# A change to a kernel

A Trainium2 kernel in raw Bass. Each change is traced through the code before it is run; then its result is given, and at the end why.

## The inputs

From the reference program:

~~~python
kernel_name = 'mk_decoder_postln_d2_seqx_r4_4818c7'
~~~

The reference program's inputs, by name, type and shape:

~~~text
x: float32 [32, 128, 256]
ctx_1024: float32 [32, 128, 256]
L0_attn_Wg: float32 [256, 256]
L0_attn_bg: float32 [256]
L0_attn_Wv: float32 [256, 256]
L0_attn_bv: float32 [256]
L0_attn_Wo: float32 [256, 256]
L0_attn_bo: float32 [256]
L0_xattn_Wq: float32 [256, 256]
L0_xattn_bq: float32 [256]
L0_xattn_Wk: float32 [256, 256]
L0_xattn_bk: float32 [256]
L0_xattn_Wv: float32 [256, 256]
L0_xattn_bv: float32 [256]
L0_xattn_Wo: float32 [256, 256]
L0_xattn_bo: float32 [256]
L0_ffn_w_int8: int32 [256, 256]
L0_ffn_weight_scale: float32 []
L0_ffn_bias: float32 [256]
L1_attn_ln_w: float32 [256]
L1_attn_ln_b: float32 [256]
L1_attn_v_w: float32 [512, 256]
L1_attn_v_b: float32 [512]
L1_attn_mx_w: float32 [1152, 256]
L1_attn_mx_b: float32 [1152]
L1_attn_h_w: float32 [256, 512]
L1_attn_h_b: float32 [256]
L1_attn_qk_gamma: float32 [2, 128]
L1_attn_qk_beta: float32 [2, 128]
L1_attn_ema_delta: float32 [256, 16, 1]
L1_attn_ema_alpha: float32 [256, 16, 1]
L1_attn_ema_beta: float32 [256, 16, 1]
L1_attn_ema_gamma: float32 [256, 16]
L1_attn_ema_omega: float32 [256]
L1_attn_rb_alpha: float32 [1, 128]
L1_attn_rb_beta: float32 [1, 128]
L1_xattn_Wq: float32 [1024, 256]
L1_xattn_bq: float32 [1024]
L1_xattn_Wk: float32 [1024, 256]
L1_xattn_bk: float32 [1024]
L1_xattn_Wv: float32 [1024, 256]
L1_xattn_bv: float32 [1024]
L1_xattn_Wo: float32 [256, 1024]
L1_xattn_bo: float32 [256]
L1_ffn_router_w: float32 [8, 256]
L1_ffn_w1: float32 [8, 256, 1024]
L1_ffn_w2: float32 [8, 1024, 256]
~~~

## The kernel

This version passes the check below. Parts that the changes do not touch are left out, as marked.

~~~python
import math
from contextlib import ExitStack
import numpy as np
import concourse.bass as bass
from concourse import mybir
F32 = mybir.dt.float32
BF16 = mybir.dt.bfloat16
I32 = mybir.dt.int32
U32 = mybir.dt.uint32
ALU = mybir.AluOpType
ACT = mybir.ActivationFunctionType
AX = mybir.AxisListType
P = 128
B, S, D = 32, 128, 256
TILES = B * S // P
H = 16
HALF = H // 2
HD = D // H
LN_EPS = 1e-5
def pipeline(eng, rounds, unroll, steps, depth=2):
# ... lines 21 to 35 left out
def item_done(eng, sem, n, inc=1):
    eng.wait_ge(sem, (n + 1) * inc)
def slot_free(eng, sem, n, depth, inc=1):
    if type(n) is int and n < depth:
        return
    eng.wait_ge(sem, (n + (1 - depth)) * inc)
class Kit:
    def __init__(self, nc, stack, name):
        self.nc, self.stack, self.name, self.sems = nc, stack, name, []
    def sb(self, name, shape, dt=F32):
        return self.stack.enter_context(self.nc.sbuf_tensor(f"{self.name}_{name}", shape, dt))
    def ps(self, name, shape, dt=F32):
        return self.stack.enter_context(self.nc.psum_tensor(f"{self.name}_{name}", shape, dt))
    def sem(self, name):
        handle = self.stack.enter_context(self.nc.semaphore(f"{self.name}_{name}"))
        self.sems.append(handle.num)
        return handle
# ... lines 53 to 58 left out
            def _(sp):
                for first, last in zip(firsts, lasts):
                    sp.sem_clear(range(first, last + 1))
# ... lines 62 to 69 left out
def identity_f32(nc, pool, t, made):
    pool.memset(t[:, :], 0.0).then_inc(made, 1)
    pool.wait_ge(made, 1)
    pool.affine_select(out=t[:, :], in_=t[:, :], compare_op=ALU.not_equal, fill=1.0, base=0,
                       pattern=[[-1, P]], channel_multiplier=1).then_inc(made, 1)
def l0_attn(nc, x_in, wgv, bgv, att_out):
    with ExitStack() as stack:
        kit = Kit(nc, stack, "l0a")
# ... lines 78 to 82 left out
        ident = kit.sb("ident", [P, P])
# ... lines 84 to 87 left out
        kit = Kit(nc, stack, "l0ap")
# ... lines 89 to 91 left out
        xt = kit.sb("xt", [P, 2, D])
# ... lines 93 to 95 left out
        ps_t = [kit.ps(f"ps_t{u}", [P, D]) for u in range(2)]
        ps_gv = [kit.ps(f"ps_gv{u}", [P, 2 * D]) for u in range(2)]
        w_loaded, b_loaded, made = kit.sem("w_loaded"), kit.sem("b_loaded"), kit.sem("ident_made")
        x_loaded = [kit.sem(f"x_loaded{u}") for u in range(2)]
        xt_ready, xt_copied, gv_ready = kit.sem("xt_ready"), kit.sem("xt_copied"), kit.sem("gv_ready")
# ... lines 101 to 108 left out
                def load(k, u):
                    slot_free(sp, xt_ready, 2 * k + u, 2)
                    sp.dma_start(x[:, u, :], x_in[2 * k + u, :, :]).then_inc(x_loaded[u], 16)
# ... lines 112 to 135 left out
                def copy_xt(k, u):
                    n = 2 * k + u
                    item_done(act, xt_ready, n)
                    slot_free(act, gv_ready, n, 2)
                    act.activation(xt[:, u, :], ps_t[u][:, :], ACT.Copy).then_inc(xt_copied, 1)
# ... lines 141 to 180 left out
        kit = Kit(nc, stack, "l0ah")
# ... lines 182 to 364 left out
                def store(k, u):
                    item_done(sp, normalised, 2 * k + u)
                    sp.dma_start(att_out[k, :, u * P:(u + 1) * P], o[:, u, :, :].rearrange("p h d -> p (h d)")).then_inc(o_stored[u], 16)
# ... lines 368 to 373 left out
        self.stats = kit.sb("ln_stats", [P, 2, 6])
        self.mv = kit.sb("ln_mv", [P, 2, 2])
        self.ve = kit.sb("ln_ve", [P, 2, 1])
        self.rstd = kit.sb("ln_rstd", [P, 2, 1])
        self.half = kit.sb("ln_half", [P, 1])
        self.spare = kit.sb("ln_spare", [P, 1])
        self.eps = kit.sb("ln_eps", [P, 1])
        self.half_set = kit.sem("ln_half_set")
        self.stats_done, self.mv_done = kit.sem("ln_stats_done"), kit.sem("ln_mv_done")
        self.ve_done, self.rstd_done = kit.sem("ln_ve_done"), kit.sem("ln_rstd_done")
    def preset(self, pool):
        pool.memset(self.half[:, :], -0.5).then_inc(self.half_set, 1)
        pool.memset(self.eps[:, :], LN_EPS).then_inc(self.half_set, 1)
        pool.wait_ge(self.half_set, 2)
# ... lines 388 to 400 left out
    def apply(self, dve, out, r, n, u, normed):
        item_done(dve, self.rstd_done, n)
        dve.tensor_scalar(out, r, self.mv[:, u, 0:1], self.rstd[:, u, :], ALU.subtract, ALU.mult).then_inc(normed, 1)
# ... lines 404 to 407 left out
        kit = Kit(nc, stack, name)
        ident = kit.sb("ident", [P, P])
# ... lines 410 to 412 left out
        at = kit.sb("at", [P, 2, feats])
# ... lines 414 to 417 left out
        ps_t = [kit.ps(f"ps_t{u}", [P, feats]) for u in range(2)]
        ps_y = [kit.ps(f"ps_y{u}", [P, D]) for u in range(2)]
        w_loaded, b_loaded, made = kit.sem("w_loaded"), kit.sem("b_loaded"), kit.sem("ident_made")
        a_loaded = [kit.sem(f"a_loaded{u}") for u in range(2)]
        x_loaded = [kit.sem(f"x_loaded{u}") for u in range(2)]
        stored = [kit.sem(f"stored{u}") for u in range(2)]
        transposed, at_copied, projected = kit.sem("transposed"), kit.sem("at_copied"), kit.sem("projected")
        x_biased, residual_done, normed = kit.sem("x_biased"), kit.sem("residual_done"), kit.sem("normed")
        norm = NormSteps(kit)
# ... lines 427 to 466 left out
                def store(k, u):
                    n = 2 * k + u
                    item_done(act, normed, n)
                    act.dma_start(x_out[n, :, :], y[:, u, :]).then_inc(stored[u], 16)
# ... lines 471 to 483 left out
                def root(k, u):
                    norm.root(pool, 2 * k + u, u, normed)
# ... lines 486 to 496 left out
                def apply(k, u):
                    n = 2 * k + u
                    slot_free(dve, stored[u], k, 1, 16)
                    norm.apply(dve, y[:, u, :], r[:, u, :], n, u, normed)
# ... lines 501 to 504 left out
        kit = Kit(nc, stack, "l0x")
        ident = kit.sb("ident", [P, P])
# ... lines 507 to 522 left out
        ps_t = kit.ps("ps_t", [P, 4, P])
# ... lines 524 to 556 left out
                def load(k, b):
                    for c, src in enumerate((x_in, ctx)):
                        slot_free(sp, xct_ready, k, 2)
                        sp.dma_start(xc[:, b, c, :], src[k, :, :]).then_inc(xc_loaded[c][b], 16)
                def store(n, k, b, u):
                    item_done(sp, normalised, n)
                    sp.dma_start(att_out[k, :, u * P:(u + 1) * P],
                                 o[:, u, :, :].rearrange("p h d -> p (h d)")).then_inc(o_stored[u], 16)
# ... lines 565 to 690 left out
def l0_ffn(nc, x_in, w_int, w_scale, bias_row, x_out):
    magic = 1.5 * 2.0 ** 23
    with ExitStack() as stack:
        kit = Kit(nc, stack, "ffn")
        ident = kit.sb("ident", [P, P])
# ... lines 696 to 705 left out
        half = kit.sb("half", [P, 1])
        xs = kit.sb("xs", [P, 2, D])
# ... lines 708 to 711 left out
        ps_t = [kit.ps(f"ps_t{u}", [P, D], BF16) for u in range(2)]
        ps_y = [kit.ps(f"ps_y{u}", [P, D]) for u in range(2)]
# ... lines 714 to 719 left out
        x_loaded = [kit.sem(f"x_loaded{u}") for u in range(2)]
        stored = [kit.sem(f"stored{u}") for u in range(2)]
        norm = NormSteps(kit)
        with nc.Block() as block:
# ... lines 724 to 752 left out
                def root(k, u):
                    norm.root(pool, 2 * k + u, u, normed)
# ... lines 755 to 772 left out
                def store(k, u):
                    n = 2 * k + u
                    item_done(act, normed, n)
                    act.dma_start(x_out[n, :, :], y[:, u, :]).then_inc(stored[u], 16)
# ... lines 777 to 799 left out
            def _(dve):
# ... lines 801 to 836 left out
                def apply(k, u):
                    n = 2 * k + u
                    slot_free(dve, stored[u], k, 1, 16)
                    norm.apply(dve, y[:, u, :], r[:, u, :], n, u, normed)
                pipeline(dve, TILES // 2, 2, [(0, statistics), (2, residual), (0, quantise), (3, apply)])
        kit.clear_semaphores()
L, BM, Z, HV, NE = B, S, 128, 512, 16
BQ = P // L
def mega_norm(nc, x_in, ln_w, ln_b, xn_out):
    with ExitStack() as stack:
        kit = Kit(nc, stack, "mn")
# ... lines 848 to 852 left out
        wb_loaded, normed, scaled, shifted = (kit.sem(n) for n in ("wb_loaded", "normed", "scaled", "shifted"))
        x_loaded = [kit.sem(f"x_loaded{u}") for u in range(2)]
        stored = [kit.sem(f"stored{u}") for u in range(2)]
        norm = NormSteps(kit)
        with nc.Block() as block:
            @block.sync
            def _(sp):
                sp.dma_start(wb[:, 0, :], bcast(ln_w)).then_inc(wb_loaded, 16)
                sp.dma_start(wb[:, 1, :], bcast(ln_b)).then_inc(wb_loaded, 16)
                def load(k, u):
                    n = 2 * k + u
                    slot_free(sp, normed, n, 2)
                    sp.dma_start(x[:, u, :], x_in[n, :, :]).then_inc(x_loaded[u], 16)
                pipeline(sp, TILES // 2, 2, [(0, load)])
            @block.vector
            def _(dve):
                def statistics(k, u):
                    n = 2 * k + u
                    item_done(dve, x_loaded[u], k, 16)
                    norm.statistics(dve, x[:, u, :], n, u, normed)
                def apply(k, u):
                    n = 2 * k + u
                    slot_free(dve, scaled, n, 2)
                    norm.apply(dve, xh[:, u, :], x[:, u, :], n, u, normed)
                pipeline(dve, TILES // 2, 2, [(0, statistics), (1, apply)])
            @block.gpsimd
            def _(pool):
                norm.preset(pool)
                pool.wait_ge(wb_loaded, 32)
                def root(k, u):
                    norm.root(pool, 2 * k + u, u, normed)
# ... lines 884 to 893 left out
            def _(act):
                def store(k, u):
                    n = 2 * k + u
                    item_done(act, shifted, n)
                    act.dma_start(xn_out[n, :, :], y[:, u, :]).then_inc(stored[u], 16)
# ... lines 899 to 902 left out
def mega_conv(nc, xn, ema, gamma, omega, toep, mx_out):
    G, CH = 4, D // 4
    with ExitStack() as stack:
        kit = Kit(nc, stack, "mc")
# ... lines 907 to 912 left out
        lag = kit.sb("lag", [P, L])
# ... lines 914 to 919 left out
        xg = kit.sb("xg", [P, BM, CH])
        o = kit.sb("o", [P, BM, CH])
        ps = [kit.ps(f"ps{i}", [P, 4, BM]) for i in range(2)]
# ... lines 923 to 928 left out
        with nc.Block() as block:
# ... lines 930 to 951 left out
            def _(pool):
                pool.iota(lag[:, :], pattern=[[1, L]], base=0, channel_multiplier=0,
                          allow_small_or_imprecise_dtypes=True).then_inc(lag_set, 1)
                pool.memset(kp[:, :, 0:L - 1], 0.0).then_inc(pad_zeroed, 1)
                pool.memset(t[:, :, :], 0.0).then_inc(t_zeroed, 1)
# ... lines 957 to 1007 left out
def mega_attn(nc, x_in, xn_in, mx_in, m, x_out):
    with ExitStack() as stack:
        kit = Kit(nc, stack, "ma")
        ident = kit.sb("ident", [P, P])
# ... lines 1012 to 1029 left out
        xt = kit.sb("xt", [P, 2, 4, P])
# ... lines 1031 to 1041 left out
        ps_t = kit.ps("ps_t", [P, 4, P])
# ... lines 1043 to 1045 left out
        ps_h = kit.ps("ps_h", [P, HV])
# ... lines 1047 to 1060 left out
        x_loaded = [kit.sem(f"x_loaded{u}") for u in range(2)]
        stored = [kit.sem(f"stored{u}") for u in range(2)]
        norm = NormSteps(kit)
# ... lines 1064 to 1067 left out
        with nc.Block() as block:
            @block.sync
            def _(sp):
# ... lines 1071 to 1078 left out
                def load(k, u):
                    n = 2 * k + u
                    for c, src in enumerate((xn_in, mx_in)):
                        slot_free(sp, xt_ready, n, 2)
                        sp.dma_start(xin[:, u, c, :], tiles(src)[n, :, :, :]).then_inc(xin_loaded[c][u], 16)
                def load_x(k, u):
                    n = 2 * k + u
                    slot_free(sp, diff_done, n, 2)
                    slot_free(sp, x_doubled, n, 2)
                    sp.dma_start(x[:, u, :], tiles(x_in)[n, :, :, :]).then_inc(x_loaded[u], 16)
                def store(k, u):
                    n = 2 * k + u
                    item_done(sp, normed, n)
                    sp.dma_start(tiles(x_out)[n, :, :, :], y[:, u, :]).then_inc(stored[u], 16)
# ... lines 1093 to 1096 left out
            def _(pool):
# ... lines 1098 to 1109 left out
                def root(k, u):
                    norm.root(pool, 2 * k + u, u, normed)
                pipeline(pool, TILES // 2, 2, [(1, add_hb), (2, double_x), (2, root)])
            @block.scalar
            def _(act):
                def copy_xt(k, u):
# ... lines 1116 to 1145 left out
                def copy_et(k, u):
# ... lines 1147 to 1149 left out
                    act.activation(et[:, u, :], ps_e[:, :], ACT.Copy).then_inc(et_copied, 1)
# ... lines 1151 to 1158 left out
            def _(dve):
                dve.wait_ge(w_loaded, 13 * 16)
# ... lines 1161 to 1192 left out
                def gate(k, u):
# ... lines 1194 to 1216 left out
                def softmax_max(k, u):
# ... lines 1218 to 1222 left out
                    dve.tensor_reduce(st[:, u, 0:1], s[:, u, :], AX.X, ALU.max, negate=True).then_inc(maxed, 1)
# ... lines 1224 to 1236 left out
                def mix(k, u):
# ... lines 1238 to 1245 left out
                    dve.scalar_tensor_tensor(out=gx[:, u, :], in0=h2[:, u, :], scalar=0.5, in1=x[:, u, :],
                                             op0=ALU.mult, op1=ALU.subtract).then_inc(diff_done, 1)
# ... lines 1248 to 1259 left out
                def apply(k, u):
                    n = 2 * k + u
                    slot_free(dve, stored[u], k, 1, 16)
                    norm.apply(dve, y[:, u, :], r[:, u, :], n, u, normed)
# ... lines 1264 to 1266 left out
            def _(pe):
                pe.wait_ge(made, 2)
# ... lines 1269 to 1271 left out
                pe.wait_ge(w_loaded, 13 * 16)
# ... lines 1273 to 1280 left out
                def attend(k, u):
# ... lines 1282 to 1285 left out
                    pe.matmul(ps_h[:, :], et[:, u, :], v2[:, u, :], start=True, stop=True).then_inc(attended, 1)
# ... lines 1287 to 1298 left out
                def transpose_e(k, u):
# ... lines 1300 to 1302 left out
                    pe.transpose(ps_e[:, :], e[:, u, :], ident[:, :]).then_inc(e_transposed, 1)
# ... lines 1304 to 1323 left out
def l1_xattn(nc, x_in, ctx, w, att_out):
# ... lines 1325 to 1331 left out
    with ExitStack() as stack:
        kit = Kit(nc, stack, "l1x")
        ident = kit.sb("ident", [P, P])
# ... lines 1335 to 1347 left out
        ps_t = kit.ps("ps_t", [P, 4, P])
# ... lines 1349 to 1362 left out
        with nc.Block() as block:
            @block.gpsimd
            def _(pool):
                identity_f32(nc, pool, ident, made)
            @block.sync
            def _(sp):
# ... lines 1369 to 1373 left out
                def load(t, b):
                    for c, src in enumerate((x_in, ctx)):
                        slot_free(sp, xct_ready, t, 2)
                        sp.dma_start(xc[:, b, c, :], src[t, :, :]).then_inc(xc_loaded[c][b], 16)
                def store(n, t, b, j, s):
                    item_done(sp, normalised, n)
                    sp.dma_start(att_out[t, :, QF * j:QF * j + QF],
                                 o[:, s, :, :].rearrange("p h d -> p (h d)")).then_inc(o_stored[s], 16)
# ... lines 1382 to 1385 left out
            def _(pe):
                pe.wait_ge(made, 2)
# ... lines 1388 to 1424 left out
                def apply(n, t, b, j, s):
# ... lines 1426 to 1436 left out
            def _(act):
                def copy_xct(t, b):
                    item_done(act, xct_ready, t)
                    slot_free(act, v_projected, UNITS * t + UNITS - 1, 2 * UNITS)
                    act.activation(xct[:, b, :, :].rearrange("p a n -> p (a n)"),
                                   ps_t[:, :, :].rearrange("p a n -> p (a n)"), ACT.Copy).then_inc(xct_copied, 1)
# ... lines 1443 to 1446 left out
                def copy_et(n, t, b, j, s):
                    item_done(act, e_transposed, n)
                    slot_free(act, applied, n, 2)
                    act.activation(et[:, s, :, :], ps_e[:, :, :], ACT.Copy).then_inc(et_copied, 1)
                pipeline(act, rounds, 2 * UNITS, [(3, per_unit8(copy_et)), (0, per_tile8(copy_xct)), (2, per_unit8(exponentials))])
            @block.vector
            def _(dve):
                dve.memset(va[:, :, :, W:W + 1], 1.0).then_inc(ones_set, 1)
                dve.wait_ge(weights_loaded, 5 * 16)
                def add_bias(n, t, b, j, s):
                    item_done(dve, qk_projected, n)
                    slot_free(dve, scored, n, 2)
                    dve.tensor_tensor(qkt[:, s, :, :, :], ps_qk[s][:, :, :, :],
                                      b_qk[:, j, :, :].unsqueeze(3).to_broadcast([P, 2, 2, P]), ALU.add).then_inc(qk_biased, 1)
# ... lines 1461 to 1464 left out
                def shift(n, t, b, j, s):
                    item_done(dve, scored, n)
                    dve.tensor_reduce(st[:, s, 0, :], ps_s[:, :, 0:2, :], AX.X, ALU.max).then_inc(maxed, 1)
                    item_done(dve, maxed, n)
                    slot_free(dve, exped, n, 2)
                    dve.tensor_tensor(sx[:, s, :, :].rearrange("p (r g) j -> p r g j", g=2), ps_s[:, :, 0:2, :],
                                      st[:, s, 0, :].rearrange("p (r g) -> p r g", g=2).unsqueeze(3).to_broadcast([P, 2, 2, P]),
                                      ALU.subtract).then_inc(shifted, 1)
# ... lines 1473 to 1477 left out
                    slot_free(dve, o_stored[s], n // 2, 1, 16)
                    dve.tensor_tensor(o[:, s, :, :], po[:, :, 0:W], spread(st[:, s, 1, :], W), ALU.mult).then_inc(normalised, 1)
                pipeline(dve, rounds, 2 * UNITS, [(2, per_unit8(shift)), (1, per_unit8(add_bias)), (3, per_unit8(normalise))])
# ... lines 1481 to 1495 stand in the diff
        ident = kit.sb("ident", [P, P])
# ... lines 1497 to 1506 stand in the diff
        top = kit.sb("top", [P, 2, TILES])
        pick = kit.sb("pick", [P, TILES])
        gk = kit.sb("gk", [P, 5, TILES])
# ... lines 1510 to 1525 stand in the diff
                identity_f32(nc, pool, ident, made)
                pool.memset(ones[:, :], 1.0).then_inc(preset, 1)
# ... lines 1528 to 1590 stand in the diff
                    count[0] += 1
                    dve.wait_ge(step, count[0])
                def over_experts(a):
                    return a.unsqueeze(2).to_broadcast([P, TILES, EXPERTS])
# ... lines 1595 to 1612 left out
                then(dve.tensor_copy(run[0][:, :, :, :], ps_c[:, :, :, :]))
                shift, a = 1, 0
                while shift < TILES:
                    then(dve.tensor_copy(run[1 - a][:, :, 0:shift, :], run[a][:, :, 0:shift, :]))
# ... lines 1617 to 1730 stand in the diff
    l0_attn(nc, t["x"], t["wgv"], t["bgv"], att0)
    attention_output(nc, "l0ao", att0, t["wo0"], t["bo0"], t["x"], x1)
    att1 = nc.dram_tensor("att1", (TILES, P, D), F32, kind="Internal").ap()
    l0_xattn(nc, x1, t["ctx"], t["xwq"], t["xwk"], t["xwv"], t["xbq"], t["xbk"], t["xbv"], att1)
    attention_output(nc, "l0xo", att1, t["xwo"], t["xbo"], x1, x2)
    l0_ffn(nc, x2, t["fw"], t["fs"], t["fb"], x3)
    xn, mx = (nc.dram_tensor(n, (L, BM, D), F32, kind="Internal").ap() for n in ("xn", "mx"))
    toep = nc.dram_tensor("toep", (L, D, L), F32, kind="Internal").ap()
    mega_norm(nc, x3, t["mlnw"], t["mlnb"], xn)
    mega_conv(nc, xn, t["ema"], t["emag"], t["emao"], toep, mx)
    mega_attn(nc, x3, xn, mx, {k[1:]: v for k, v in t.items() if k[0] == "m"}, x4)
# ... lines 1742 to 1748 stand in the diff
    def a(name):
        return np.asarray(inputs[name])
    def padded(w):
        wide = np.zeros(w.shape[:-1] + (H, 32), w.dtype)
        wide[..., :HD] = w.reshape(w.shape[:-1] + (H, HD))
# ... lines 1754 to 1766 left out
    half = Z // 2
# ... lines 1768 to 1771 left out
    arrays |= {
# ... lines 1773 to 1779 left out
        "mzp": np.concatenate([mb[None, D:D + Z], a("L1_attn_qk_gamma"), a("L1_attn_qk_beta")]).T,
        "mrot": rot.astype(np.float32), "msame": same.astype(np.float32),
        "mab": np.stack([ab, np.roll(ab, half, axis=1)], axis=1).transpose(2, 0, 1),
    }
    bqk = np.stack([a("L1_xattn_bq"), a("L1_xattn_bk")]).reshape(2, 4, 2, P)
# ... lines 1785 to 1791 stand in the diff
    t = {k: nc.dram_tensor(f"in_{k}", v.shape, mybir.dt.from_np(v.dtype), kind="ExternalInput").ap()
         for k, v in arrays.items()}
    out = nc.dram_tensor("out_0", (B, S, D), F32, kind="ExternalOutput").ap()
# ... lines 1795 to 1797 left out
~~~

## The check

Each version is built for the chip and then run in the instruction-level simulator with its race detector on. The run must end, and the outputs must be finite and agree with the reference within bounds. A version can fail by a data race, a semaphore race, a deadlock, NaN or inf, wrong values, a read of memory that it has not written, or a refusal by the build. The simulator fills memory that was never written with NaN and refuses most reads of bytes that still belong to an earlier tile. The race detector takes semaphore waits and drains, with what follows from them, as order. Queue order serves between TensorE's matmuls and transposes, except in the row-tile case below; on another engine it does not order a compute instruction's write after an earlier compute instruction's read, whatever the distance. It also counts as data races, when nothing orders them, two engines on one PSUM bank and 32-partition quadrant, reads included; two matmuls from different row tiles of one tiling mode into one bank and quadrant; and two Pool instructions in which different Q7 cores both read or both write the same 16 partitions, the cores being counted from each operand's start partition. A wait on an engine's compute instruction covers its earlier compute instructions. Most reads of SBUF or PSUM bytes last written under another tensor's name are refused, padding included.

## Change 1, to the kernel above

~~~diff
--- before.py
+++ after.py
@@ -1481,15 +1481,18 @@
         kit.clear_semaphores()
 EXPERTS, FFN, TOPK = 8, 1024, 2
 CAPACITY = max(1, int(1.25 * (B * S) / EXPERTS * TOPK))
-def l1_moe(nc, x_in, router, w1, w2, x_out):
+def l1_moe(nc, x_in, router, w12, x_out):
+    xs = nc.dram_tensor("xs", (SLOTS, D), F32, kind="Internal").ap()
+    ys = nc.dram_tensor("ys", (SLOTS, D), F32, kind="Internal").ap()
     with ExitStack() as stack:
         kit = Kit(nc, stack, "moe")
         acc = kit.sb("acc", [P, TILES, D])
-        xt = kit.sb("xt", [P, 2, TILES, P])
-        gate = kit.sb("gate", [P, EXPERTS, TILES])
-        moe_route(nc, x_in, router, acc, xt, gate)
-        moe_experts(nc, w1, w2, acc, xt, gate, x_out)
-def moe_route(nc, x_in, router, acc, xt, gate):
+        gate = kit.sb("gate", [P, TOPK, TILES])
+        slot = kit.sb("slot", [P, TOPK, TILES], U32)
+        expert = kit.sb("expert", [P, GROUPS], I32)
+        moe_route(nc, x_in, router, acc, gate, slot, expert)
+        moe_experts(nc, w12, acc, gate, slot, expert, xs, ys, x_out)
+def moe_route(nc, x_in, router, acc, gate, slot, expert):
     N = TILES * EXPERTS
     with ExitStack() as stack:
         kit = Kit(nc, stack, "mr")
@@ -1497,10 +1500,21 @@
         ones = kit.sb("ones", [P, P])
         upto = kit.sb("upto", [P, P])
         rw = kit.sb("rw", [P, 2, EXPERTS])
-        xcur = kit.sb("xcur", [P, 2, D])
         xtc = kit.sb("xtc", [P, 2, D])
         lg = kit.sb("lg", [P, TILES, EXPERTS])
         prio = kit.sb("prio", [P, EXPERTS])
+        before = kit.sb("before", [P, EXPERTS, EXPERTS])
+        levels = kit.sb("levels", [P, EXPERTS, MAX_GROUPS])
+        over = kit.sb("over", [P, EXPERTS, MAX_GROUPS])
+        index = kit.sb("index", [P, GROUPS, EXPERTS])
+        ended = kit.sb("ended", [P, GROUPS, EXPERTS])
+        at = kit.sb("at", [P, GROUPS])
+        cnt = kit.sb("cnt", [P, EXPERTS])
+        grp = kit.sb("grp", [P, EXPERTS])
+        sums = kit.sb("sums", [P, EXPERTS, EXPERTS])
+        first = kit.sb("first", [P, EXPERTS])
+        end = kit.sb("end", [P, EXPERTS])
+        base = kit.sb("base", [P, 2, EXPERTS])
         big = kit.sb("big", [P, 2, TILES, EXPERTS])
         eq = kit.sb("eq", [P, TILES, EXPERTS])
         hot = kit.sb("hot", [P, 2, TILES, EXPERTS])
@@ -1510,16 +1524,18 @@
         run = [kit.sb(f"run{i}", [P, 2, TILES, EXPERTS]) for i in range(2)]
         pos = kit.sb("pos", [P, 2, TILES, EXPERTS])
         gg = kit.sb("gg", [P, 2, TILES, EXPERTS])
+        kept = kit.sb("kept", [P, 2, TILES])
+        sf = kit.sb("sf", [P, 2, TILES])
         ps_t = [kit.ps(f"ps_t{u}", [P, 2, P]) for u in range(2)]
         ps_l = [kit.ps(f"ps_l{u}", [P, 512]) for u in range(2)]
         ps_w = kit.ps("ps_w", [P, 2, TILES, EXPERTS])
         ps_c = kit.ps("ps_c", [P, 2, TILES, EXPERTS])
-        names = ("made", "preset", "cut", "w_loaded", "transposed", "xt_copied", "xt_kept", "routed", "lg_copied",
+        names = ("made", "preset", "cut", "w_loaded", "transposed", "xt_copied", "routed", "lg_copied",
                  "step", "exped", "counted")
-        (made, preset, cut, w_loaded, transposed, xt_copied, xt_kept, routed, lg_copied,
+        (made, preset, cut, w_loaded, transposed, xt_copied, routed, lg_copied,
          step, exped, counted) = (kit.sem(n) for n in names)
-        x_loaded = [kit.sem(f"x_loaded{u}") for u in range(2)]
-        acc_loaded = kit.sem("acc_loaded")
+        LOAD = 4
+        x_loaded = [kit.sem(f"x_loaded{i}") for i in range(TILES // LOAD)]
         with nc.Block() as block:
             @block.gpsimd
             def _(pool):
@@ -1528,63 +1544,63 @@
                 pool.memset(upto[:, :], 1.0).then_inc(preset, 1)
                 pool.iota(prio[:, :], pattern=[[-1, EXPERTS]], base=EXPERTS, channel_multiplier=0,
                           allow_small_or_imprecise_dtypes=True).then_inc(preset, 1)
-                pool.wait_ge(preset, 3)
+                pool.memset(before[:, :, :], 1.0).then_inc(preset, 1)
+                pool.iota(levels[:, :, :], pattern=[[0, EXPERTS], [GROUP, MAX_GROUPS]], base=0, channel_multiplier=0,
+                          allow_small_or_imprecise_dtypes=True).then_inc(preset, 1)
+                pool.iota(index[:, :, :], pattern=[[1, GROUPS], [0, EXPERTS]], base=0, channel_multiplier=0,
+                          allow_small_or_imprecise_dtypes=True).then_inc(preset, 1)
+                pool.wait_ge(preset, 6)
                 pool.affine_select(out=upto[:, :], in_=upto[:, :], compare_op=ALU.is_ge, fill=0.0, base=0,
                                    pattern=[[1, P]], channel_multiplier=-1).then_inc(cut, 1)
+                pool.affine_select(out=before[:, :, :], in_=before[:, :, :], compare_op=ALU.is_gt, fill=0.0, base=0,
+                                   pattern=[[1, EXPERTS], [-1, EXPERTS]], channel_multiplier=0).then_inc(cut, 1)
             @block.sync
             def _(sp):
                 sp.dma_start(rw[:, :, :], router.rearrange("(k p) n -> p k n", p=P)).then_inc(w_loaded, 16)
-                sp.dma_start(acc[:, :, :], x_in.rearrange("t p d -> p t d")).then_inc(acc_loaded, 16)
-                def load(k, u):
-                    n = 2 * k + u
-                    slot_free(sp, transposed, n, 2)
-                    sp.dma_start(xcur[:, u, :], x_in[n, :, :]).then_inc(x_loaded[u], 16)
-                pipeline(sp, TILES // 2, 2, [(0, load)])
-                sp.wait_ge(acc_loaded, 16)
+                for i in range(TILES // LOAD):
+                    sp.dma_start(acc[:, LOAD * i:LOAD * i + LOAD, :],
+                                 x_in[LOAD * i:LOAD * i + LOAD, :, :].rearrange("t p d -> p t d")).then_inc(x_loaded[i], 16)
             @block.tensor
             def _(pe):
                 pe.wait_ge(made, 2)
                 pe.wait_ge(w_loaded, 16)
-                def transposes(k, u):
-                    n = 2 * k + u
-                    item_done(pe, x_loaded[u], k, 16)
-                    slot_free(pe, xt_kept, n, 2)
+                def transposes(n):
+                    pe.wait_ge(x_loaded[n // LOAD], 16)
+                    slot_free(pe, xt_copied, n, 2)
                     for c in range(2):
-                        last = pe.transpose(ps_t[u][:, c, :], xcur[:, u, c * P:(c + 1) * P], ident[:, :])
+                        last = pe.transpose(ps_t[n % 2][:, c, :], acc[:, n, c * P:(c + 1) * P], ident[:, :])
                     last.then_inc(transposed, 1)
-                def logits(k, u):
-                    n = 2 * k + u
+                def logits(n):
                     item_done(pe, xt_copied, n)
                     slot_free(pe, lg_copied, n, 2)
                     for c in range(2):
-                        last = pe.matmul(ps_l[u][:, 0:EXPERTS], xtc[:, u, c * P:(c + 1) * P], rw[:, c, :], start=c == 0, stop=c == 1)
+                        last = pe.matmul(ps_l[n % 2][:, 0:EXPERTS], xtc[:, n % 2, c * P:(c + 1) * P], rw[:, c, :],
+                                         start=c == 0, stop=c == 1)
                     last.then_inc(routed, 1)
-                pipeline(pe, TILES // 2, 2, [(0, transposes), (1, logits)])
-                pe.wait_ge(cut, 1)
+                unrolled(TILES, [(0, transposes), (1, logits)])
+                pe.wait_ge(cut, 2)
                 pe.wait_ge(step, ONE_HOTS_DONE)
                 flat = hot[:, :, :, :].rearrange("p k t e -> p (k t e)")
                 pe.matmul(ps_w[:, :, :, :].rearrange("p k t e -> p (k t e)"), upto[:, :], flat, start=True, stop=True)
                 pe.matmul(ps_c[:, :, :, :].rearrange("p k t e -> p (k t e)"), ones[:, :], flat, start=True, stop=True).then_inc(counted, 1)
             @block.scalar
             def _(act):
-                def copy_xt(k, u):
-                    n = 2 * k + u
+                def copy_xt(n):
                     item_done(act, transposed, n)
                     slot_free(act, routed, n, 2)
-                    act.activation(xtc[:, u, :], ps_t[u][:, :, :].rearrange("p c t -> p (c t)"), ACT.Copy).then_inc(xt_copied, 1)
-                    act.activation(xt[:, :, n, :], ps_t[u][:, :, :], ACT.Copy).then_inc(xt_kept, 1)
-                pipeline(act, TILES // 2, 2, [(0, copy_xt)])
+                    act.activation(xtc[:, n % 2, :], ps_t[n % 2][:, :, :].rearrange("p c t -> p (c t)"), ACT.Copy).then_inc(xt_copied, 1)
+                unrolled(TILES, [(0, copy_xt)])
                 act.wait_ge(step, DIFF_DONE)
                 act.activation(gk[:, 1, :], gk[:, 0, :], ACT.Exp).then_inc(exped, 1)
             @block.vector
             def _(dve):
-                def copy_logits(k, u):
-                    n = 2 * k + u
+                def copy_logits(n):
                     item_done(dve, routed, n)
-                    dve.tensor_scalar(lg[:, n, :], ps_l[u][:, 0:EXPERTS], 1.0, None, ALU.mult).then_inc(lg_copied, 1)
-                pipeline(dve, TILES // 2, 2, [(0, copy_logits)])
+                    dve.tensor_scalar(lg[:, n, :], ps_l[n % 2][:, 0:EXPERTS], 1.0, None, ALU.mult).then_inc(lg_copied, 1)
+                unrolled(TILES, [(0, copy_logits)])
                 dve.wait_ge(lg_copied, TILES)
-                dve.wait_ge(preset, 3)
+                dve.wait_ge(preset, 6)
+                dve.wait_ge(cut, 2)
                 count = [0]
                 def then(ins):
                     ins.then_inc(step, 1)
@@ -1617,114 +1633,193 @@
                     then(dve.tensor_tensor(run[1 - a][:, :, shift:, :], run[a][:, :, shift:, :],
                                            run[a][:, :, 0:TILES - shift, :], ALU.add))
                     shift, a = 2 * shift, 1 - a
+                total = run[a][:, :, TILES - 1, :]
+                then(dve.tensor_tensor(cnt[:, :], total[:, 0, :], total[:, 1, :], ALU.add))
+                then(dve.tensor_tensor(over[:, :, :], cnt[:, :].unsqueeze(2).to_broadcast([P, EXPERTS, MAX_GROUPS]),
+                                       levels[:, :, :], ALU.is_gt))
+                then(dve.tensor_reduce(grp[:, :], over[:, :, :], AX.X, ALU.add))
+                then(dve.tensor_tensor(sums[:, :, :], grp[:, :].unsqueeze(1).to_broadcast([P, EXPERTS, EXPERTS]),
+                                       before[:, :, :], ALU.mult))
+                then(dve.tensor_reduce(first[:, :], sums[:, :, :], AX.X, ALU.add))
+                then(dve.tensor_tensor(end[:, :], first[:, :], grp[:, :], ALU.add))
+                then(dve.tensor_tensor(ended[:, :, :], index[:, :, :],
+                                       end[:, :].unsqueeze(1).to_broadcast([P, GROUPS, EXPERTS]), ALU.is_ge))
+                then(dve.tensor_reduce(at[:, :], ended[:, :, :], AX.X, ALU.add))
+                then(dve.tensor_scalar(expert[:, :], at[:, :], float(EXPERTS - 1), None, ALU.min))
                 then(dve.tensor_copy(pos[:, :, 0:1, :], ps_w[:, :, 0:1, :]))
                 then(dve.tensor_tensor(pos[:, :, 1:, :], ps_w[:, :, 1:, :], run[a][:, :, 0:TILES - 1, :], ALU.add))
                 then(dve.scalar_tensor_tensor(out=gg[:, :, :, :], in0=pos[:, :, :, :], scalar=float(CAPACITY), in1=hot[:, :, :, :],
                                               op0=ALU.is_le, op1=ALU.mult))
+                then(dve.tensor_reduce(kept[:, :, :], gg[:, :, :, :], AX.X, ALU.add))
+                then(dve.tensor_tensor(gate[:, :, :], kept[:, :, :], gk[:, 3:5, :], ALU.mult))
+                then(dve.tensor_scalar(base[:, 0, :], first[:, :], float(GROUP), -1.0, ALU.mult, ALU.add))
+                then(dve.tensor_tensor(base[:, 1, :], base[:, 0, :], total[:, 0, :], ALU.add))
                 for c in range(2):
-                    then(dve.tensor_tensor(pos[:, c, :, :], gg[:, c, :, :], over_experts(gk[:, 3 + c, :]), ALU.mult))
-                then(dve.tensor_tensor(gate[:, :, :].rearrange("p e t -> p t e"), pos[:, 0, :, :], pos[:, 1, :, :], ALU.add))
+                    then(dve.tensor_tensor(gg[:, c, :, :], pos[:, c, :, :], base[:, c, :].unsqueeze(1).to_broadcast([P, TILES, EXPERTS]), ALU.add))
+                then(dve.tensor_tensor(pos[:, :, :, :], gg[:, :, :, :], hot[:, :, :, :], ALU.mult))
+                then(dve.tensor_reduce(sf[:, :, :], pos[:, :, :, :], AX.X, ALU.add))
+                then(dve.tensor_copy(slot[:, :, :], sf[:, :, :]))
         kit.clear_semaphores()
 ONE_HOTS_DONE = 11
 DIFF_DONE = 12
-def moe_experts(nc, w1, w2, acc, xt, gate, x_out):
-    CT = 4
-    CHUNKS, FC = TILES // CT, FFN // P
+def moe_experts(nc, w12, acc, gate, slot, expert, xs, ys, x_out):
+    FC, Q, WB, HB, YB = FFN // P, GROUP // P, 3, 4, 4
+    W2 = 2 * FFN
     with ExitStack() as stack:
         kit = Kit(nc, stack, "me")
-        w1s = kit.sb("w1s", [P, 2, FFN])
-        w2s = kit.sb("w2s", [P, FC, D])
-        h = kit.sb("h", [P, 2, FC, CT * P])
-        y = kit.sb("y", [P, 2, D])
-        carrier = kit.sb("carrier", [P, 1])
-        ps_h = [kit.ps(f"ps_h{i}", [P, CT * P]) for i in range(4)]
-        ps_y = [kit.ps(f"ps_y{i}", [P, D]) for i in range(4)]
-        names = ("w1_loaded", "w2_loaded", "hidden", "gelued", "down", "added", "normed")
-        w1_loaded, w2_loaded, hidden, gelued, down, added, normed = (kit.sem(n) for n in names)
-        stored = [kit.sem(f"stored{u}") for u in range(2)]
-        norm = NormSteps(kit)
-        def item(f):
-            return lambda e, c: f(CHUNKS * e + c, e, c)
+        ident = kit.sb("ident", [P, P])
+        w = kit.sb("w", [P, WB, W2 + FC * D])
+        xg = kit.sb("xg", [P, 3, Q, D])
+        xt = kit.sb("xt", [P, 2, 2, GROUP])
+        h = kit.sb("h", [P, 2, FC, GROUP])
+        yo = kit.sb("yo", [P, 2, Q, D])
+        yg = kit.sb("yg", [P, 2 * YB, TOPK, D])
+        r1 = kit.sb("r1", [P, 2, D])
+        stats = kit.sb("stats", [P, TILES, 6])
+        mv = kit.sb("mv", [P, TILES, 2])
+        ve = kit.sb("ve", [P, TILES])
+        rstd = kit.sb("rstd", [P, TILES])
+        half = kit.sb("half", [P, YB])
+        eps = kit.sb("eps", [P, YB])
+        out = kit.sb("out", [P, YB, D])
+        ps_t = [kit.ps(f"ps_t{i}", [P, 2, GROUP]) for i in range(2)]
+        ps_h = [kit.ps(f"ps_h{i}", [P, 2, GROUP]) for i in range(HB)]
+        ps_y = [kit.ps(f"ps_y{i}", [P, 2 * D]) for i in range(Q)]
+        names = ("made", "half_set", "dispatched", "transposed", "xt_copied", "hidden", "gelued", "down", "y_copied",
+                 "first_added", "both_added", "stats_done", "mv_done", "ve_done", "rstd_done", "normed")
+        (made, half_set, dispatched, transposed, xt_copied, hidden, gelued, down, y_copied,
+         first_added, both_added, stats_done, mv_done, ve_done, rstd_done, normed) = (kit.sem(n) for n in names)
+        w_loaded = [kit.sem(f"w_loaded{i}") for i in range(WB)]
+        xg_loaded = [kit.sem(f"xg_loaded{i}") for i in range(3)]
+        yo_stored = [kit.sem(f"yo_stored{i}") for i in range(2)]
+        gathered = [kit.sem(f"gathered{i}") for i in range(2 * YB)]
+        stored = [kit.sem(f"stored{i}") for i in range(YB)]
         with nc.Block() as block:
+            @block.gpsimd
+            def _(pool):
+                for t in range(TILES):
+                    for k in range(TOPK):
+                        pool.indirect_dma_start(xs, bass.IndirectOffsetOnAxis(slot[:, k, t:t + 1], 0),
+                                                acc[:, t, :], None).then_inc(dispatched, 16)
+                identity_f32(nc, pool, ident, made)
+                pool.memset(half[:, :], -0.5).then_inc(half_set, 1)
+                pool.memset(eps[:, :], LN_EPS).then_inc(half_set, 1)
+                pool.wait_ge(half_set, 2)
+                for i in range(2):
+                    pool.wait_ge(yo_stored[i], 16 * ((GROUPS + 1 - i) // 2))
+                def gather(b):
+                    for t in range(YB * b, YB * b + YB):
+                        slot_free(pool, both_added, t, 2 * YB)
+                        for k in range(TOPK):
+                            pool.indirect_dma_start(yg[:, t % (2 * YB), k, :], None, ys,
+                                                    bass.IndirectOffsetOnAxis(slot[:, k, t:t + 1], 0)).then_inc(gathered[t % (2 * YB)], 16)
+                def root(b):
+                    at = slice(YB * b, YB * b + YB)
+                    pool.wait_ge(mv_done, YB * (b + 1))
+                    pool.tensor_tensor(ve[:, at], mv[:, at, 1], eps[:, :], ALU.add).then_inc(ve_done, 1)
+                    pool.wait_ge(ve_done, b + 1)
+                    pool.tensor_tensor(rstd[:, at], ve[:, at], half[:, :], ALU.pow).then_inc(rstd_done, 1)
+                unrolled(TILES // YB, [(0, gather), (1, root)])
             @block.sync
             def _(sp):
-                def load(e, c):
-                    if c:
-                        return
-                    slot_free(sp, hidden, e, 1, CHUNKS * FC)
-                    sp.dma_start(w1s[:, :, :], w1[e, :, :].rearrange("(k p) f -> p k f", p=P)).then_inc(w1_loaded, 16)
-                    slot_free(sp, down, e, 1, CHUNKS * CT)
-                    sp.dma_start(w2s[:, :, :], w2[e, :, :].rearrange("(k p) d -> p k d", p=P)).then_inc(w2_loaded, 16)
-                pipeline(sp, EXPERTS, CHUNKS, [(0, load)])
-                def store(k, u):
-                    item_done(sp, normed, 2 * k + u)
-                    sp.dma_start(x_out[2 * k + u, :, :], y[:, u, :]).then_inc(stored[u], 16)
-                pipeline(sp, TILES // 2, 2, [(0, store)])
-                for u in range(2):
-                    sp.wait_ge(stored[u], 16 * TILES // 2)
+                def load_w(j):
+                    slot_free(sp, down, j, WB, Q)
+                    e = sp.value_load(expert[0:1, j:j + 1], min_val=0, max_val=EXPERTS - 1)
+                    sp.dma_start(w[:, j % WB, :], w12[bass.ds(e, 1), :, :].rearrange("e p n -> (e p) n")).then_inc(w_loaded[j % WB], 16)
+                def load_x(j):
+                    if j == 0:
+                        sp.wait_ge(dispatched, 16 * TOPK * TILES)
+                    slot_free(sp, transposed, j, 3)
+                    sp.dma_start(xg[:, j % 3, :, :], xs[GROUP * j:GROUP * j + GROUP, :].rearrange("(q p) d -> p q d", p=P)
+                                 ).then_inc(xg_loaded[j % 3], 16)
+                def store_y(j):
+                    item_done(sp, y_copied, j, Q)
+                    sp.dma_start(ys[GROUP * j:GROUP * j + GROUP, :].rearrange("(q p) d -> p q d", p=P),
+                                 yo[:, j % 2, :, :]).then_inc(yo_stored[j % 2], 16)
+                unrolled(GROUPS, [(0, load_w), (0, load_x), (3, store_y)])
+                def store(t):
+                    item_done(sp, normed, t)
+                    sp.dma_start(x_out[t, :, :], out[:, t % YB, :]).then_inc(stored[t % YB], 16)
+                unrolled(TILES, [(0, store)])
+                for i in range(YB):
+                    sp.wait_ge(stored[i], 16 * TILES // YB)
             @block.tensor
             def _(pe):
-                def up(n, e, c):
-                    if c == 0:
-                        item_done(pe, w1_loaded, e, 16)
-                    for f in range(FC):
-                        if f < 4:
-                            slot_free(pe, gelued, FC * n + f, 4) if type(n) is int else pe.wait_ge(gelued, FC * n + f - 3)
-                        else:
-                            pe.wait_ge(gelued, FC * n + f - 3)
-                        for kk in range(2):
-                            last = pe.matmul(ps_h[f % 4][:, :], w1s[:, kk, f * P:(f + 1) * P],
-                                             xt[:, kk, CT * c:CT * c + CT, :], start=kk == 0, stop=kk == 1)
+                pe.wait_ge(made, 2)
+                def transposes(j):
+                    item_done(pe, xg_loaded[j % 3], j // 3, 16)
+                    slot_free(pe, xt_copied, j, 2)
+                    for q in range(Q):
+                        for c in range(2):
+                            last = pe.transpose(ps_t[j % 2][:, c, q * P:(q + 1) * P], xg[:, j % 3, q, c * P:(c + 1) * P], ident[:, :])
+                    last.then_inc(transposed, 1)
+                def up(j):
+                    item_done(pe, w_loaded[j % WB], j // WB, 16)
+                    item_done(pe, xt_copied, j)
+                    for i in range(FC // 2):
+                        slot_free(pe, gelued, FC // 2 * j + i, HB)
+                        for f in (2 * i, 2 * i + 1):
+                            for c in range(2):
+                                last = pe.matmul(ps_h[i % HB][:, f % 2, :], w[:, j % WB, FFN * c + f * P:FFN * c + f * P + P],
+                                                 xt[:, j % 2, c, :], start=c == 0, stop=c == 1)
                         last.then_inc(hidden, 1)
-                def down_(n, e, c):
-                    if c == 0:
-                        item_done(pe, w2_loaded, e, 16)
-                    pe.wait_ge(gelued, FC * n + FC)
-                    for q in range(CT):
-                        slot_free(pe, added, CT * n + q, 4)
+                def down_(j):
+                    pe.wait_ge(gelued, FC // 2 * (j + 1))
+                    for q in range(Q):
+                        slot_free(pe, y_copied, Q * j + q, Q)
                         for f in range(FC):
-                            last = pe.matmul(ps_y[q][:, :], h[:, c % 2, f, q * P:(q + 1) * P], w2s[:, f, :],
-                                             start=f == 0, stop=f == FC - 1)
+                            last = pe.matmul(ps_y[q][:, 0:D], h[:, j % 2, f, q * P:(q + 1) * P],
+                                             w[:, j % WB, W2 + D * f:W2 + D * f + D], start=f == 0, stop=f == FC - 1)
                         last.then_inc(down, 1)
-                pipeline(pe, EXPERTS, CHUNKS, [(0, item(up)), (1, item(down_))])
+                unrolled(GROUPS, [(0, transposes), (1, up), (2, down_)])
             @block.scalar
             def _(act):
-                def gelu(n, e, c):
-                    slot_free(act, down, CT * n + CT - 1, 2 * CT)
-                    for f in range(FC):
-                        act.wait_ge(hidden, FC * n + f + 1)
-                        act.activation(h[:, c % 2, f, :], ps_h[f % 4][:, :], ACT.Gelu).then_inc(gelued, 1)
-                pipeline(act, EXPERTS, CHUNKS, [(0, item(gelu))])
+                def gelu(j):
+                    slot_free(act, down, j, 2, Q)
+                    for i in range(FC // 2):
+                        item_done(act, hidden, FC // 2 * j + i)
+                        act.activation(h[:, j % 2, 2 * i:2 * i + 2, :], ps_h[i % HB][:, :, :], ACT.Gelu).then_inc(gelued, 1)
+                unrolled(GROUPS, [(0, gelu)])
             @block.vector
             def _(dve):
-                def add(e, t, q):
-                    dve.wait_ge(down, TILES * e + t + 1)
-                    slot_free(dve, added, TILES * e + t, TILES)
-                    dve.scalar_tensor_tensor(out=acc[:, t, :], in0=ps_y[q][:, :], scalar=gate[:, e, bass.ds(t, 1)],
-                                             in1=acc[:, t, :], op0=ALU.mult, op1=ALU.add).then_inc(added, 1)
-                def accumulate(e, c):
-                    for q in range(CT):
-                        add(e, CT * c + q, q)
-                pipeline(dve, EXPERTS - 1, CHUNKS, [(0, accumulate)])
-                def add_last(c, q):
-                    add(EXPERTS - 1, CT * c + q, q)
-                def statistics(c, q):
-                    t = CT * c + q
-                    dve.wait_ge(added, TILES * (EXPERTS - 1) + t + 1)
-                    if type(t) is not int:
-                        dve.memset(carrier[:, :], 0.0)
-                    norm.statistics(dve, acc[:, t, :], t, q % 2, normed)
-                def apply(c, q):
-                    slot_free(dve, stored[q % 2], 2 * c + q // 2, 1, 16)
-                    norm.apply(dve, y[:, q % 2, :], acc[:, CT * c + q, :], CT * c + q, q % 2, normed)
-                pipeline(dve, TILES // CT, CT, [(0, add_last), (1, statistics), (2, apply)], depth=6)
-            @block.gpsimd
-            def _(pool):
-                norm.preset(pool)
-                def root(k, u):
-                    norm.root(pool, 2 * k + u, u, normed)
-                pipeline(pool, TILES // 2, 2, [(0, root)])
+                def copy_xt(j):
+                    item_done(dve, transposed, j)
+                    slot_free(dve, hidden, j, 2, FC // 2)
+                    dve.tensor_copy(xt[:, j % 2, :, :], ps_t[j % 2][:, :, :]).then_inc(xt_copied, 1)
+                def copy_y(j):
+                    slot_free(dve, yo_stored[j % 2], j // 2, 1, 16)
+                    for q in range(Q):
+                        item_done(dve, down, Q * j + q)
+                        dve.tensor_copy(yo[:, j % 2, q, :], ps_y[q][:, 0:D]).then_inc(y_copied, 1)
+                unrolled(GROUPS, [(0, copy_xt), (2, copy_y)])
+                def combine(t):
+                    item_done(dve, gathered[t % (2 * YB)], t // (2 * YB), 16 * TOPK)
+                    slot_free(dve, both_added, t, 2)
+                    dve.scalar_tensor_tensor(out=r1[:, t % 2, :], in0=yg[:, t % (2 * YB), 0, :], scalar=gate[:, 0, t:t + 1],
+                                             in1=acc[:, t, :], op0=ALU.mult, op1=ALU.add).then_inc(first_added, 1)
+                    item_done(dve, first_added, t)
+                    dve.scalar_tensor_tensor(out=acc[:, t, :], in0=yg[:, t % (2 * YB), 1, :], scalar=gate[:, 1, t:t + 1],
+                                             in1=r1[:, t % 2, :], op0=ALU.mult, op1=ALU.add).then_inc(both_added, 1)
+                    item_done(dve, both_added, t)
+                    dve.bn_stats(stats[:, t, :], acc[:, t, :]).then_inc(stats_done, 1)
+                    item_done(dve, stats_done, t)
+                    dve.bn_aggr(mv[:, t, :], stats[:, t, :]).then_inc(mv_done, 1)
+                def apply(t):
+                    item_done(dve, rstd_done, t // YB)
+                    slot_free(dve, stored[t % YB], t // YB, 1, 16)
+                    dve.tensor_scalar(out[:, t % YB, :], acc[:, t, :], mv[:, t, 0:1], rstd[:, t:t + 1],
+                                      ALU.subtract, ALU.mult).then_inc(normed, 1)
+                unrolled(TILES, [(0, combine), (YB, apply)])
         kit.clear_semaphores()
+def unrolled(count, steps):
+    for s in range(count + max(lag for lag, _ in steps)):
+        for lag, f in steps:
+            if 0 <= s - lag < count:
+                f(s - lag)
+GROUP = 256
+GROUPS = (TOPK * B * S - EXPERTS) // GROUP + EXPERTS
+MAX_GROUPS = B * S // GROUP
+SLOTS = GROUPS * GROUP
 def decoder(nc, t, out):
     x1, x2, x3, x4, x5 = (nc.dram_tensor(f"x{n}", (TILES, P, D), F32, kind="Internal").ap() for n in range(1, 6))
     att0 = nc.dram_tensor("att0", (TILES, P, D), F32, kind="Internal").ap()
@@ -1742,7 +1837,7 @@
     att2 = nc.dram_tensor("att2", (TILES, P, 4 * D), F32, kind="Internal").ap()
     l1_xattn(nc, x4, t["ctx"], {k[1:]: v for k, v in t.items() if k[0] == "y"}, att2)
     attention_output(nc, "l1xo", att2, t["ywo"], t["ybo"], x4, x5)
-    l1_moe(nc, x5, t["router"], t["w1"], t["w2"], out)
+    l1_moe(nc, x5, t["router"], t["w12"], out)
 def kernel(**inputs):
     import concourse.bacc as bacc
     from concourse.bass_utils import run_bass_kernel_spmd
@@ -1785,7 +1880,9 @@
     arrays |= {
         "ywq": a("L1_xattn_Wq").T, "ywk": a("L1_xattn_Wk").T, "ywv": a("L1_xattn_Wv").T, "ywo": a("L1_xattn_Wo").T,
         "ybqk": bqk.transpose(3, 1, 0, 2), "ybv": a("L1_xattn_bv"), "ybo": a("L1_xattn_bo"),
-        "router": a("L1_ffn_router_w").T, "w1": a("L1_ffn_w1"), "w2": a("L1_ffn_w2"),
+        "router": a("L1_ffn_router_w").T,
+        "w12": np.concatenate([a("L1_ffn_w1").reshape(EXPERTS, 2, P, FFN).transpose(0, 2, 1, 3).reshape(EXPERTS, P, 2 * FFN),
+                               a("L1_ffn_w2").reshape(EXPERTS, FFN // P, P, D).transpose(0, 2, 1, 3).reshape(EXPERTS, P, FFN // P * D)], axis=2),
     }
     arrays = {k: np.ascontiguousarray(v) for k, v in arrays.items()}
     nc = bacc.Bacc("TRN2", target_bir_lowering=False, num_devices=1)
~~~

### Trace

1. The hunks in the diff's order:
   - `l1_moe` takes `w12`, adds DRAM tensors `xs` and `ys` of (SLOTS, D), shrinks `gate`, and adds `slot` (U32) and `expert` (I32).
   - `moe_route` buffers: `xcur` goes. `before`, `levels`, `over`, `index`, `ended`, `at`, `cnt`, `grp`, `sums`, `first`, `end`, `base`, `kept` and `sf` come.
   - `moe_route` semaphores: `xt_kept` and `acc_loaded` go. `x_loaded` becomes eight semaphores.
   - Pool presets rise from 3 to 6, and `cut` from 1 to 2. `acc` is loaded in eight pieces and transposed directly.
   - The vector tail now computes group counts, expert per group, slots and gates.
   - `moe_experts` is rewritten: scatter into `xs`, 39 groups of matmuls, store to `ys`, gather, combine and norm.
   - `unrolled`, the constants, the `l1_moe` call and the host array `w12` are added.

2. Constants. `GROUPS = (TOPK * B * S - EXPERTS) // GROUP + EXPERTS` is (8192 - 8) // 256 + 8 = 31 + 8 = 39. `SLOTS` is 39 × 256 = 9984 and `MAX_GROUPS` is 16. For any counts that sum to 8192, the sum of ceil(count/256) is at most 39, so every slot lies in 0..9983.

3. Routing semaphores. `preset` gains a memset and two iotas, hence 6. `cut` has two affine_selects, hence 2, and both PE and DVE wait for 2. Piece `x_loaded[n // LOAD]` is waited to 16. `slot_free(pe, xt_copied, n, 2)` waits for n - 1, so copy n - 2 is done before its bank is rewritten. `xt_kept` was the second reader of that bank and its ACT copy is gone too. All eight pieces are waited by PE, so `acc` is landed by the end of the block. This closes.

4. Does the slot arithmetic hold? `pos` is a one-based rank. `base[:, 0, :]` is first·256 - 1, and `base[:, 1, :]` adds the first choice's total. `gg = pos + base`, masked by `hot` and summed, gives one slot per choice. A first-choice token of rank 1 gets first·256. Does `total` survive until `base`? It is a view of `run[a]`, which nothing rewrites after the loop. Are over-capacity tokens a problem? `kept` zeroes their gate while their slot remains distinct. Each added DVE step uses `then`, which increments `step` and waits. `ONE_HOTS_DONE` and `DIFF_DONE` precede the additions. The omitted lines before them are not judged here.

5. `expert` is at most `min(ended count, 7)`, so unused groups take expert 7 and the `value_load` bound of 0..7 holds. `w12` is built as [8, 128, 4096]: w1 with two chunks of 1024, then w2 with eight chunks of 256. The PE indices `FFN * c + f * P` and `W2 + D * f` match that layout.

6. PSUM in `moe_experts`: `ps_t` takes two banks, since 2 × 256 × 4 = 2048 bytes. `ps_h` takes four and `ps_y` two, so eight in all. In `ps_h`, f = 2i closes before f = 2i + 1 starts. The second start clears the bank's bits, and the Trainium skill's PSUM page says it clears bits and not data, so the finished half survives. SBUF is about 133 KiB per partition, well inside the space.

7. Group pipeline by hand. At SP trip s, `load_w(s)` waits for `down` at 2(s - 2), which is the end of group s - 3. PE reaches that in its trip s - 1 after `transposes(s-1)` and `up(s-2)`, whose loads were issued earlier. `copy_xt(j)` waits for `hidden` at 4(j - 1). `down_(j)` waits for group j - 1's copies. `copy_y(j)` waits for the store of group j - 2. For s = 10, DVE's `copy_y(8)` needs store 6, which SP issues at trip 9. No cycle appears, and the last trips drain the same way.

8. Combine pipeline. `gather(2)` for t = 8..11 waits for `both_added` 1..4, produced from gather 0. `root(0)` comes after `gather(1)`. DVE's `apply(0)` follows `combine(4)`, which gather 1 feeds. Of gather 2's tiles, `combine(8)` needs only the gather of t = 8. At the end, `root(7)` waits for `mv_done` = 32 and the last applies follow it. No deadlock is found. `gathered` is shared by two transfers but waited at the full 32 per reuse, and the next pair is issued only after the earlier one is consumed. `dispatched` is waited at its full 16 × 64 = 1024.

9. Are the scatters into `xs` in conflict? Slots are distinct, so no two rows coincide, and no duplicate destination index arises. Whether the detector resolves the actual rows of an indirect destination is not shown. This remains only a possibility.

10. Who writes `xs` before its first read? The only writer is `pool.indirect_dma_start(xs, bass.IndirectOffsetOnAxis(slot[:, k, t:t + 1], 0), ...)`. Its trips are 32 tiles × 2 choices × 128 rows = 8192 rows, each to a distinct slot.
    The reader is `sp.dma_start(xg[:, j % 3, :, :], xs[GROUP * j:GROUP * j + GROUP, :]...)` for every j in 0..38, which is 9984 rows. At least 9984 - 8192 = 1792 rows are read without having been written, whatever the routing. No memset or fill of `xs` stands in the diff, and `xs` is `kind="Internal"`, created in this very function.

11. Could those rows be skipped? `load_x` has no condition on the group count, and a group's tail past its expert's count is loaded with the rest. An expert with 1000 tokens leaves rows 1000..1023 of its four groups unwritten. Only a stray zero fill would spare them, and the stated rule is a NaN fill.

12. Does the stale row stay harmless? Its result goes to a row of `ys` that no `slot` names, and matmul columns are independent per token, so `up` and `down_` keep the rows apart. The `pe.transpose` takes 128 tokens against `ident`. The Trainium skill gives a transpose as `out = in.T @ identity`; if it is evaluated as a plain product, NaN times zero spreads to all tokens of that 128-row block. Even when it passes data through, the NaN, if no check stops it, reaches `ps_t`, `xt`, the gelu and `ys`. The read itself is of unwritten bytes in either case.

13. Weighing. The waits, banks, space and arithmetic all close. The scatter overlap is only possible. The load of at least 1792 unwritten rows of `xs` happens on every schedule, and comes before any use of the values. The forecast is a failure on the read of never-written memory; the same bytes could otherwise be reported as NaN on the way.

Verdict before the run: it reads memory that it has not written, or goes out of bounds (chance of passing: 20 in 100).

### Result

The version produced NaN or inf.

~~~text
NonfiniteError: xs has 52480 nan elements, 80.078125%
~~~

## Trying a fix

Steps 10 and 11 found it. The message's 52480 elements at 80.078125% give a read of 65536, one `GROUP` of 256 rows by `D`; 205 rows of `xs` were NaN and 51 scattered. `load_x` needs every row written beforehand.

~~~diff
--- before.py
+++ after.py
@@ -1669,4 +1669,5 @@
         kit = Kit(nc, stack, "me")
         ident = kit.sb("ident", [P, P])
+        zero = kit.sb("zero", [P, Q, D])
         w = kit.sb("w", [P, WB, W2 + FC * D])
         xg = kit.sb("xg", [P, 3, Q, D])
@@ -1686,7 +1687,7 @@
         ps_h = [kit.ps(f"ps_h{i}", [P, 2, GROUP]) for i in range(HB)]
         ps_y = [kit.ps(f"ps_y{i}", [P, 2 * D]) for i in range(Q)]
-        names = ("made", "half_set", "dispatched", "transposed", "xt_copied", "hidden", "gelued", "down", "y_copied",
+        names = ("zeroed", "filled", "made", "half_set", "dispatched", "transposed", "xt_copied", "hidden", "gelued", "down", "y_copied",
                  "first_added", "both_added", "stats_done", "mv_done", "ve_done", "rstd_done", "normed")
-        (made, half_set, dispatched, transposed, xt_copied, hidden, gelued, down, y_copied,
+        (zeroed, filled, made, half_set, dispatched, transposed, xt_copied, hidden, gelued, down, y_copied,
          first_added, both_added, stats_done, mv_done, ve_done, rstd_done, normed) = (kit.sem(n) for n in names)
         w_loaded = [kit.sem(f"w_loaded{i}") for i in range(WB)]
@@ -1698,4 +1699,6 @@
             @block.gpsimd
             def _(pool):
+                pool.memset(zero[:, :, :], 0.0).then_inc(zeroed, 1)
+                pool.wait_ge(filled, 16 * GROUPS)
                 for t in range(TILES):
                     for k in range(TOPK):
@@ -1723,4 +1726,8 @@
             @block.sync
             def _(sp):
+                sp.wait_ge(zeroed, 1)
+                for j in range(GROUPS):
+                    sp.dma_start(xs[GROUP * j:GROUP * j + GROUP, :].rearrange("(q p) d -> p q d", p=P),
+                                 zero[:, :, :]).then_inc(filled, 16)
                 def load_w(j):
                     slot_free(sp, down, j, WB, Q)
~~~

Thirty-nine fills cover all 9984 rows of `xs`. Pool waits for `filled` at 624 before any scatter, and `dispatched` carries that order to `load_x`. Zero rows stay finite through `up`, `gelu` and `down_`, and no `slot` names them. The patch adds 2 KiB per partition and two semaphores. The remaining risk is a second fault behind the first, above all the 64 mutually unordered scatters into `xs`. Chance of passing: 77 in 100.

The patched version passed the check.

The pass confirms that filling `xs` before the scatters is enough, and that the check accepts 64 scatters with no wait between them; the patched version was not run on a chip. This cures the fault that the check reports. The wait at 16 × `GROUPS` is needed, since a slot may name any row. It gives up overlap: the scatters wait for the whole fill, and SP issues the first `load_w` only after it has issued the 39 fills. The fill could also stand during `moe_route`, which was not run.

## Why change 1 failed

The deciding rule is the check's: memory that was never written holds NaN, and `kind="Internal"` gives `xs` no contents. Before the change `moe_experts` read no padded scratch. `copy_xt` wrote every tile of `xt`, the experts ran over all of them, and `gate` weighted the results.

On a chip (not run) the harm is unclear. Stray rows reach only `ys` rows that no `slot` names. The Trainium skill's TensorE page gives the transpose as `out = in.T @ identity`; whether a NaN bit pattern left in DRAM would spread through it to neighbouring tokens is left open here. If the transpose only moves data, the fill changes no output on a chip, and there the patch only quiets the check.

The trace in hindsight. The cause was reached in step 10, and step 11 showed that `load_x` has no condition. Step 13 put "the read of never-written memory" first; the report came as the NaN that it named second. One number is slightly off: step 6's "about 133 KiB" comes to 137,660 bytes, 134.4 KiB, with `moe`'s own buffers. These counts recompute: 39 groups, eight banks, 1024 for `dispatched`, store 6 at trip 9. Step 9's doubt about the indirect scatters is settled for the check, since the patched version keeps them and passes. Step 12's spread through the transpose was conditional and stays open. Step 4 left the omitted one-hot lines unjudged.

To carry over. When a change scatters rows into a padded scratch tensor and then loads it in whole fixed-size groups, count rows written against rows read, and look for a write of every padding row that is ordered before the load. Where that fill also covers rows that the scatter writes, it must be ordered before the scatter too.
